# A change to a kernel

A Trainium2 kernel in raw Bass. Each change is traced through the code before it is run; then its result is given, and at the end why.

## The kernel

This version passes the check below. Parts that the changes do not touch are left out, as marked.

~~~python
from contextlib import ExitStack
import concourse.bass as bass
from concourse import mybir
F32 = mybir.dt.float32
F32R = mybir.dt.float32r
BF16 = mybir.dt.bfloat16
I32 = mybir.dt.int32
U32 = mybir.dt.uint32
ALU = mybir.AluOpType
ACT = mybir.ActivationFunctionType
AX = mybir.AxisListType
P = 128
HEADS = 12
ALPHA = 0.35
EPS = 1e-5
FOUR_THIRDS_DOWN = 1.3333332538604736
EXPONENT_BITS = 0x7F800000
HPU = 4
TILE_COLS = 32
PARTS = 3
PRODUCTS = 7
Q_PART = (0, 0, 0, 1, 1, 1, 2)
K_PART = (0, 1, 2, 0, 1, 2, 0)
Q_RUNS = ((0, 3, 0, 0), (3, 3, 1, 0), (6, 1, 2, 0))
K_RUNS = ((0, 3, 0, 1), (3, 3, 0, 1), (6, 1, 0, 0))
LEAD = 7
def decoder_layer(nc, x, emb, qkv_w, qkv_b, proj_w, proj_b, ffn_w1, ffn_b1, ffn_w2, out):
    BATCH, SEQ = x.shape
    C = emb.shape[1]
    F = ffn_w1.shape[0]
    HD = C // HEADS
    SCALE = float(HD) ** -0.5
    CH = C // 2
    CB = C - P
    WIDE = P + 2 * CB
    TT = SEQ // P
    NT = BATCH * TT
    GROUPS = HEADS // HPU
    STACK = PRODUCTS * HD
    ROWS = STACK + PARTS
    KT = TT
    FT = F // P
    UNIT_CH = HPU * HD
    UNITS = BATCH * GROUPS
    BLOCKS = (((0, 0), (0, 1)), ((1, 0), (1, 1)), ((0, 2), (1, 2)))
    QKT = len(BLOCKS)
    qk_parts = nc.dram_tensor("qk_parts", [BATCH, QKT, PARTS, P, SEQ], BF16, kind="Internal").ap()
    out_t = out.rearrange("b (p t) c -> b p t c", p=P)
    with ExitStack() as ctx:
        def sb(name, shape, dt=F32):
            return ctx.enter_context(nc.sbuf_tensor(name, shape, dt))
        def sem(name):
            return ctx.enter_context(nc.semaphore(name))
        ps = ctx.enter_context(nc.psum_tensor("ps", [P, 8, 512], F32))
        ids = sb("ids", [P, NT], I32)
        h = sb("h", [P, NT, C])
        z = sb("z", [P, 2, TT, WIDE])
        stats = sb("stats", [P, NT, 6])
        mv = sb("mv", [P, NT, 2])
        rstd = sb("rstd", [P, NT])
        minus_half = sb("minus_half", [P, TT])
        eps = sb("eps", [P, 1])
        root = sb("root", [P, NT])
        ident = sb("ident", [P, P])
        ident16 = sb("ident16", [P, P], BF16)
        prob = sb("prob", [P, KT, HPU, SEQ])
        def borrow(kt, at, *shape):
            room = prob[:, kt:kt + 2, :, :].rearrange("p k h n -> p (k h n)")
            return room[:, at:at + shape[0] * shape[1]].rearrange("p (a b) -> p a b", a=shape[0])
        wq_nat = borrow(0, 0, QKT, WIDE)
        w1_nat = borrow(0, QKT * WIDE, FT, WIDE)
        wv_nat = borrow(0, (QKT + FT) * WIDE, 2, WIDE)[0:CH]
        wp_nat = borrow(0, (QKT + FT + 2) * WIDE, 2, WIDE)[0:CH]
        qk32, rest = borrow(2, 0, QKT, SEQ), borrow(2, QKT * SEQ, QKT, SEQ)
        a_cur = borrow(0, 0, TT, WIDE)
        hid32 = borrow(0, TT * WIDE, 2, SEQ)
        qkvT = [sb(f"qkvT_{n}", [P, 2, 3 * C], F32R) for n in ("hi", "lo")]
        projT = [sb(f"projT_{n}", [P, 2, C], F32R) for n in ("hi", "lo")]
        w1T = [sb(f"w1T_{n}", [P, 2, F], F32R) for n in ("hi", "lo")]
        w2 = sb("w2", [P, FT, C])
        w2s = [sb(f"w2_{n}", [P, FT, C], F32R) for n in ("hi", "lo")]
        vbias = sb("vbias", [P, C])
        pbias = sb("pbias", [P, C])
        X = [[sb(f"X{i}_{n}", [P, SEQ], F32R) for n in ("hi", "lo", "both")] for i in range(2)]
        b1 = sb("b1", [P, FT])
        qkb = sb("qkb", [P, QKT])
        qkb_s = sb("qkb_s", [P, QKT])
        qk_scale = sb("qk_scale", [P, QKT])
        xT = sb("xT", [P, 2, BATCH * SEQ])
        attn = xT[:, :, :].rearrange("p a (b c) -> p (a b) c", c=UNIT_CH)[:, 0:UNITS * TT, :].rearrange(
            "p (u t) c -> p u t c", u=UNITS)
        xmax_b = sb("xmax_b", [P, 2, BATCH])
        xmax = sb("xmax", [P, 2])
        wmax_p = sb("wmax_p", [P, 2, 2])
        wmax = sb("wmax", [P, 2])
        powers = sb("powers", [P, 2, 2])
        xpow = sb("xpow", [P, 2])
        wpow = sb("wpow", [P, 2])
        raw = sb("raw", [P, 2])
        raw43 = sb("raw43", [P, 2])
        cs = sb("cs", [P, 2])
        inv = sb("inv", [P, 2])
        parts = sb("parts", [P, QKT, PARTS, SEQ], BF16)
        v_all = sb("v_all", [P, BATCH, KT, C])
        QS = [sb(f"QS{g}", [ROWS, HPU, SEQ], BF16) for g in range(GROUPS)]
        KS = [sb(f"KS{g}", [ROWS, HPU, SEQ], BF16) for g in range(GROUPS)]
        VU = [sb(f"VU{g}", [P, KT, HPU, TILE_COLS]) for g in range(GROUPS)]
        negmax = sb("negmax", [P, TT, HPU])
        negrest = sb("negrest", [P, TT, HPU])
        mparts = sb("mparts", [P, TT, PARTS, HPU], BF16)
        mrows = sb("mrows", [PARTS * HPU, SEQ], BF16)
        o_sb = sb("o_sb", [P, SEQ])
        rden = sb("rden", [P, TT, HPU])
        hid = [sb(f"hid_{n}", [P, FT, SEQ], F32R) for n in ("hi", "lo")]
        newton = sb("newton", [P, 3, NT])
        ids_in = sem("ids_in")
        gathered = [sem(f"gathered{b}") for b in range(BATCH)]
        wq_in, wp_in, w1_in, small_in, w2_in = (sem(n) for n in ("wq_in", "wp_in", "w1_in", "small_in", "w2_in"))
        consts = sem("consts")
        stats_done, aggr_done, rstd_steps, z_done = (sem(n) for n in ("stats_done", "aggr_done", "rstd_steps", "z_done"))
        root_done, wv_in = sem("root_done"), sem("wv_in")
        w_hi_done, w_lo_done, bias_added = sem("w_hi_done"), sem("w_lo_done"), sem("bias_added")
        wmax_steps, w2_hi_done, w2_lo_done, doubled = (sem(n) for n in ("wmax_steps", "w2_hi_done", "w2_lo_done", "doubled"))
        turned, untied = sem("turned"), sem("untied")
        xmax_steps, xmax_ready, wmax_ready = (sem(n) for n in ("xmax_steps", "xmax_ready", "wmax_ready"))
        xpow_ready, wpow_ready, cs_steps, w_scaled = (sem(n) for n in ("xpow_ready", "wpow_ready", "cs_steps", "w_scaled"))
        filled = sem("filled")
        qkb_ready = sem("qkb_ready")
        x_hi_done, x_lo_done, qk_mm, qk_taken, v_mm, v_taken = (sem(n) for n in ("x_hi_done", "x_lo_done", "qk_mm", "qk_taken", "v_mm", "v_taken"))
        hi_done, rest_done, mid_done, lo_done = (sem(n) for n in ("hi_done", "rest_done", "mid_done", "lo_done"))
        stored = [sem(f"stored{j}") for j in range(QKT)]
        qk_in = [sem(f"qk_in{g}") for g in range(GROUPS)]
        m_in = [sem(f"m_in{g}") for g in range(GROUPS)]
        vu_ready = sem("vu_ready")
        a_mm, a_read = sem("a_mm"), sem("a_read")
        m_parts, m_turned, m_taken = (sem(n) for n in ("m_parts", "m_turned", "m_taken"))
        b_mm, p_ready = sem("b_mm"), sem("p_ready")
        pv_done = sem("pv_done")
        o_taken, o_turned, rden_ready, attn_ready = (sem(n) for n in ("o_taken", "o_turned", "rden_ready", "attn_ready"))
        a_copied, a_turned, aT_hi, aT_lo, proj_mm, h1_ready = (sem(n) for n in ("a_copied", "a_turned", "aT_hi", "aT_lo", "proj_mm", "h1_ready"))
        stats2, aggr2, eps2, rstd2, z2_done, z_turned, zT_hi, zT_lo = (sem(n) for n in ("stats2", "aggr2", "eps2", "rstd2", "z2_done", "z_turned", "zT_hi", "zT_lo"))
        f1_mm, gelu_done, hid_hi, hid_lo, f2_mm, y_ready, y_out = (sem(n) for n in ("f1_mm", "gelu_done", "hid_hi", "hid_lo", "f2_mm", "y_ready", "y_out"))
        def nat(tile, rows, j, c):
            return tile[0:rows, j, c * P:(c + 1) * P]
        weight_jobs = [(wq_in, 96, [(nat(wq_nat, P, j, c), j * P) for j in range(QKT)], qkvT, c, 0) for c in range(2)]
        weight_jobs += [(wv_in, 16, [(nat(wv_nat, CH, j, c), c * C + j * CH) for c in range(2) for j in range(2)],
                         qkvT, None, 2 * C)]
# ... lines 148 to 151 left out
        JOB_COLS = 3 * P
        def job_views(n):
            _, _, _, dst, c, col = weight_jobs[n]
            bank = ps[:, 4 + n % 4, 0:JOB_COLS]
            if c is None:
                return (bank.rearrange("p (c n) -> p c n", c=2), *(d[:, :, col:col + C] for d in dst))
            return (bank, *(d[:, c, col:col + JOB_COLS] for d in dst))
        WJ = len(weight_jobs)
        PAIRS = HPU // 2
        Q_DMAS = 16 * (len(Q_RUNS) + len(K_RUNS))
        M_DMAS = 16 * PARTS
        EARLY = ((0,) * (QKT + TT), (0,) * (QKT + TT), (0, 0, 0, 0, 0, 1, 1), (3, 3, 3, 2, 2, 2, 2))
        def wait_apart(engine, semaphore, value):
            engine.wait_ge(semaphore, value)
            engine.sem_inc(passed, 1)
        passed = sem("passed")
        block = ctx.enter_context(nc.Block())
        @block.sync
        def _(sp):
            sp.dma_start(ids[:, :].rearrange("p (b t) -> p b t", t=TT), x.rearrange("b (p t) -> p b t", t=TT)).then_inc(ids_in, 16)
            for tile, halves in enumerate(BLOCKS):
                for half, (side, g) in enumerate(halves):
                    row = side * C + g * UNIT_CH
                    sp.dma_start(wq_nat[half * UNIT_CH:(half + 1) * UNIT_CH, tile, 0:C],
                                 qkv_w[row:row + UNIT_CH, :].rearrange("(h d) c -> d h c", d=HD)).then_inc(wq_in, 16)
            sp.dma_start(wv_nat[:, :, 0:C], qkv_w[2 * C:3 * C, :].rearrange("(j p) c -> p j c", p=CH)).then_inc(wv_in, 16)
            sp.dma_start(wp_nat[:, :, 0:C], proj_w.rearrange("(j p) c -> p j c", p=CH)).then_inc(wp_in, 16)
            sp.dma_start(w1_nat[:, :, 0:C], ffn_w1.rearrange("(j p) c -> p j c", p=P)).then_inc(w1_in, 16)
            for tile, halves in enumerate(BLOCKS):
                for half, (side, g) in enumerate(halves):
                    row = side * C + g * UNIT_CH
                    sp.dma_start(qkb[half * UNIT_CH:(half + 1) * UNIT_CH, tile:tile + 1],
                                 qkv_b[row:row + UNIT_CH].rearrange("(h d o) -> d h o", d=HD, o=1),
                                 allow_slow_non_contiguous=True).then_inc(small_in, 16)
            sp.dma_start(vbias[:, :], qkv_b[2 * C:3 * C].rearrange("(a c) -> a c", a=1).broadcast_to([P, C])).then_inc(small_in, 16)
            sp.dma_start(pbias[:, :], proj_b.rearrange("(a c) -> a c", a=1).broadcast_to([P, C])).then_inc(small_in, 16)
            sp.dma_start(b1[:, :], ffn_b1.rearrange("(j p) -> p j", p=P), allow_slow_non_contiguous=True).then_inc(small_in, 16)
            sp.dma_start(w2[:, :, :], ffn_w2.rearrange("(j p) c -> p j c", p=P)).then_inc(w2_in, 16)
            def store_parts(b, tiles=range(QKT)):
                for tile in tiles:
                    sp.wait_ge(lo_done, QKT * b + tile + 1)
                    sp.dma_start(qk_parts[b, tile].rearrange("n r s -> r n s"), parts[:, tile, :, :]).then_inc(stored[tile], 16)
            def load_unit(b, g):
                for to, side, (n, count, first, step) in [(QS[g], 0, run) for run in Q_RUNS] + [(KS[g], 1, run) for run in K_RUNS]:
                    tile, half = next((i, j) for i in range(QKT) for j in range(2) if BLOCKS[i][j] == (side, g))
                    rows = slice(half * UNIT_CH, (half + 1) * UNIT_CH)
                    last = first + (count if step else 1)
                    piece = qk_parts[bass.ds(b, 1), tile, first:last, rows, :].rearrange(
                        "o n (d h) s -> (o n) d (h s)", d=HD).broadcast_to([count, HD, HPU * SEQ])
                    sp.dma_start(to[n * HD:(n + count) * HD, :, :].rearrange("r h s -> r (h s)"), piece).then_inc(qk_in[g], 16)
            store_parts(0, (0, 1))
            sp.wait_ge(filled, 11)
            sp.wait_ge(stored[0], 16)
            sp.wait_ge(stored[1], 16)
            load_unit(0, 0)
            store_parts(0, (2,))
            store_parts(1)
            load_unit(0, 1)
            store_parts(2)
            sp.wait_ge(stored[2], 16)
            load_unit(0, 2)
            store_parts(3)
            for tile in range(QKT):
                sp.wait_ge(stored[tile], 16 * BATCH)
            with sp.Fori(1, BATCH) as b:
                for g in range(GROUPS):
                    sp.wait_ge(b_mm, PAIRS * KT * (GROUPS * (b - 1) + g + 1))
                    load_unit(b, g)
            with sp.Fori(0, BATCH) as b:
                sp.wait_ge(y_ready, 2 + 2 * b + 2)
                sp.dma_start(out_t[bass.ds(b, 1), :, :, :].rearrange("o p t c -> p (o t) c"),
                             h[:, bass.ds(TT * b, TT), :]).then_inc(y_out, 16)
            sp.wait_ge(y_out, 16 * BATCH)
        @block.gpsimd
        def _(gp):
            gp.wait_ge(ids_in, 16)
            def gather(b):
                for t in range(b * TT, (b + 1) * TT):
                    gp.indirect_dma_start(
                        out=h[:, t, :], out_offset=None, in_=emb[:, :],
                        in_offset=bass.IndirectOffsetOnAxis(ap=ids[:, t:t + 1], axis=0),
                    ).then_inc(gathered[b], 16)
            gather(0)
            gp.memset(ident[:, :], 0.0).then_inc(consts, 1)
            gp.memset(ident16[:, :], 0.0).then_inc(consts, 1)
            gp.wait_ge(consts, 2)
            for m in (ident, ident16):
                gp.affine_select(out=m[:, :], in_=m[:, :], compare_op=ALU.not_equal, fill=1.0,
                                 base=0, pattern=[[-1, P]], channel_multiplier=1).then_inc(consts, 1)
            gather(1)
            gather(2)
            gather(3)
            gp.wait_ge(wmax_ready, 1)
            gp.wait_ge(filled, 4)
            gp.tensor_tensor(wpow[:, :], wmax[:, :], powers[:, 1, :], ALU.pow).then_inc(wpow_ready, 1)
            gp.wait_ge(xmax_ready, 1)
            gp.tensor_tensor(xpow[:, :], xmax[:, :], powers[:, 0, :], ALU.pow).then_inc(xpow_ready, 1)
            for n in range(QKT * BATCH):
                tile = n % QKT
                gp.wait_ge(mid_done, n + 1)
                gp.tensor_tensor(parts[:, tile, 2, :], rest[:, tile, :], parts[:, tile, 1, :], ALU.subtract).then_inc(lo_done, 1)
            def copy_v(b, g):
                chs = slice(g * UNIT_CH, (g + 1) * UNIT_CH)
                gp.tensor_tensor(
                    VU[g][:, :, :, 0:HD],
                    v_all[:, bass.ds(b, 1), :, chs].rearrange("p o t (h c) -> p (o t) h c", c=HD),
                    vbias[:, chs].rearrange("p (h c) -> p h c", c=HD).unsqueeze(1).broadcast_to([P, KT, HPU, HD]),
                    ALU.add).then_inc(vu_ready, 1)
            gp.wait_ge(v_taken, TT * BATCH)
            gp.wait_ge(filled, 17)
            for g in range(GROUPS):
                copy_v(0, g)
            gp.wait_ge(z_done, 2 * NT)
            gp.tensor_tensor(h[:, :, :], h[:, :, :], pbias[:, :].unsqueeze(1).broadcast_to([P, NT, C]),
                             ALU.add).then_inc(bias_added, 1)
            gp.wait_ge(w2_in, 16)
            gp.tensor_copy(w2s[0][:, :, :], w2[:, :, :]).then_inc(w2_hi_done, 1)
            gp.wait_ge(w2_hi_done, 1)
            gp.tensor_tensor(w2s[1][:, :, :], w2[:, :, :], w2s[0][:, :, :].bitcast(F32), ALU.subtract).then_inc(w2_lo_done, 1)
            with gp.Fori(1, BATCH) as b:
                for g in range(GROUPS):
                    gp.wait_ge(pv_done, KT + KT * (GROUPS * (b - 1) + g + 1))
                    copy_v(b, g)
            def rstd_of(b):
                wait_apart(gp, aggr2, TT * b + TT)
                gp.tensor_scalar(rstd[:, 0:TT], mv[:, 0:TT, 1], EPS, None, ALU.add).then_inc(eps2, 1)
                gp.wait_ge(eps2, b + 1)
                gp.tensor_tensor(rstd[:, 0:TT], rstd[:, 0:TT], minus_half[:, 0:TT], ALU.pow).then_inc(rstd2, 1)
# ... lines 280 to 284 left out
        def _(act):
            def roots(b):
                here = slice(b * TT, (b + 1) * TT)
                act.wait_ge(aggr_done, TT * (b + 1))
                act.activation(root[:, here], mv[:, here, 1], ACT.Sqrt, bias=eps[:, 0:1]).then_inc(root_done, 1)
            act.wait_ge(filled, 1)
            for n in range(WJ):
# ... lines 292 to 295 left out
            for b in range(BATCH):
                if b + 1 < BATCH:
                    roots(b + 1)
                for k in (2 * b, 2 * b + 1):
                    act.wait_ge(turned, WJ + k + 1)
                    act.activation(xT[:, k % 2, b * SEQ:(b + 1) * SEQ], ps[:, k % 4, :], ACT.Copy).then_inc(untied, 1)
            act.wait_ge(qkb_ready, 1)
            act.wait_ge(filled, 17)
            def smooth_hi(b):
                if b >= 2:
                    act.wait_ge(v_mm, TT * (b - 1))
                for c, to in ((0, X[b % 2][0]), (1, X[b % 2][2])):
                    act.activation(to[:, :], xT[:, c, b * SEQ:(b + 1) * SEQ], ACT.Copy,
                                   scale=inv[:, c:c + 1]).then_inc(x_hi_done, 1)
            def max_rows(b, g, first=False):
                act.wait_ge(m_turned, GROUPS * b + g + 1)
                if not first:
                    before = (b, g - 1) if g else (b - 1, GROUPS - 1)
                    act.wait_ge(m_in[before[1]], M_DMAS * (before[0] + 1))
                act.activation(mrows[:, :], ps[0:PARTS * HPU, 7, :].bitcast(BF16)[:, 0:SEQ],
                               ACT.Copy).then_inc(m_taken, 1)
                act.wait_ge(m_taken, GROUPS * b + g + 1)
                for n in range(PARTS):
                    act.dma_start(QS[g][STACK + n:STACK + n + 1, :, :], mrows[n * HPU:(n + 1) * HPU, :]).then_inc(m_in[g], 16)
            def qkv_out(b, first=False):
                for tile in range(QKT):
                    act.wait_ge(qk_mm, QKT * b + tile + 1)
                    if not first:
                        act.wait_ge(lo_done, QKT * (b - 1) + tile + 1)
                        act.wait_ge(stored[tile], 16 * b)
                    act.activation(qk32[:, tile, :], ps[:, 2 + tile, :], ACT.Identity, bias=qkb_s[:, tile:tile + 1],
                                   scale=qk_scale[:, tile:tile + 1]).then_inc(qk_taken, 1)
                    act.activation(parts[:, tile, 0, :], ps[:, 2 + tile, :], ACT.Identity, bias=qkb_s[:, tile:tile + 1],
                                   scale=qk_scale[:, tile:tile + 1]).then_inc(hi_done, 1)
                for t in range(TT):
                    act.wait_ge(v_mm, TT * b + t + 1)
                    act.activation(v_all[:, b, t, :], ps[:, 5 + t % 3, 0:C], ACT.Copy).then_inc(v_taken, 1)
            act.wait_ge(cs_steps, 5)
            smooth_hi(0)
            for b in range(BATCH):
                if b + 1 < BATCH:
                    smooth_hi(b + 1)
                qkv_out(b, first=b == 0)
            max_rows(0, 0, first=True)
            def exps(step, kt):
                for pair in range(PAIRS):
                    act.wait_ge(b_mm, PAIRS * step + pair + 1)
                    if pair == 0:
                        act.wait_ge(pv_done, step + 1)
                    act.activation(prob[:, kt, 2 * pair:2 * pair + 2, :],
                                   ps[:, 2 + 2 * pair:4 + 2 * pair, :], ACT.Exp).then_inc(p_ready, 1)
            def out_copy(unit):
                act.wait_ge(pv_done, KT + KT * (unit + 1))
                act.wait_ge(o_turned, 1 + unit)
                act.activation(o_sb[:, :], ps[:, 6, :], ACT.Copy).then_inc(o_taken, 1)
            exps(0, 0)
            def unit_exps(b, g, last=False):
                unit = GROUPS * b + g
                exps(KT * unit + 1, 1)
                exps(KT * unit + 2, 2)
                if not last:
                    nb, ng = (b, g + 1) if g + 1 < GROUPS else (b + 1, 0)
                    max_rows(nb, ng)
                exps(KT * unit + 3, 3)
                if not last:
                    exps(KT * unit + 4, 0)
                out_copy(unit)
# ... lines 363 to 367 left out
            def copy_attn(b):
                rows = attn[:, bass.ds(GROUPS * b, GROUPS), :, :].rearrange("p g t c -> p t g c")
                act.activation(a_cur[:, :, 0:P].rearrange("p t (g c) -> p t g c", g=2), rows[:, :, 0:2, :],
                               ACT.Copy).then_inc(a_copied, 1)
                act.activation(a_cur[:, :, P:WIDE].rearrange("p t (g c) -> p t g c", g=2),
                               rows[:, :, 2:3, :].broadcast_to([P, TT, 2, CB]), ACT.Copy).then_inc(a_copied, 1)
            def high(b, buffer, ready, done):
                for c, to in ((0, buffer[0]), (1, buffer[2])):
                    act.wait_ge(ready, 2 * b + c + 1)
                    act.activation(to[:, :], ps[:, c, :], ACT.Copy).then_inc(done, 1)
            def gelus(b):
                for m in range(FT):
                    act.wait_ge(f1_mm, FT * b + m + 1)
                    act.wait_ge(hid_lo, FT * b + m + 1)
                    act.activation(hid32[:, m % 2, :], ps[:, 4 + m % 2, :], ACT.Gelu, bias=b1[:, m:m + 1]).then_inc(gelu_done, 1)
            def act_batch(b, last=False):
                high(b + 1, X[0], a_turned, aT_hi)
                gelus(b)
                if not last:
                    copy_attn(b + 2)
                high(b + 1, X[1], z_turned, zT_hi)
# ... lines 389 to 398 left out
        def _(dve):
# ... lines 400 to 414 left out
            for tile, loaded, count in ((wq_nat, wq_in, 96), (wv_nat, wv_in, 16), (wp_nat, wp_in, 16), (w1_nat, w1_in, 16)):
                dve.wait_ge(loaded, count)
                dve.tensor_copy(tile[:, :, C:WIDE], tile[:, :, P:C]).then_inc(doubled, 1)
            def normal(to, rows, t, done):
                dve.tensor_scalar(to[:, 0:P], rows[:, 0:P], mv[:, t, 0:1], rstd[:, t:t + 1],
                                  ALU.subtract, ALU.mult).then_inc(done, 1)
                dve.tensor_scalar(to[:, P:WIDE].rearrange("p (a c) -> p a c", a=2),
                                  rows[:, P:C].unsqueeze(1).broadcast_to([P, 2, CB]), mv[:, t, 0:1], rstd[:, t:t + 1],
                                  ALU.subtract, ALU.mult).then_inc(done, 1)
            def low_weights(n):
                bank, hi, lo = job_views(n)
                dve.wait_ge(w_hi_done, n + 1)
                if n < 2:
                    dve.tensor_reduce(wmax_p[:, 0, n:n + 1], bank, AX.X, ALU.max,
                                      apply_absolute_value=True).then_inc(wmax_steps, 1)
                if n == 2:
                    dve.tensor_reduce(wmax_p[:, 1, :], bank, AX.X, ALU.max,
                                      apply_absolute_value=True).then_inc(wmax_steps, 1)
                dve.tensor_tensor(lo, bank, hi.bitcast(F32), ALU.subtract).then_inc(w_lo_done, 1)
            def largest(b):
                dve.wait_ge(untied, 2 * (b + 1))
                dve.tensor_reduce(xmax_b[:, :, b], xT[:, :, b * SEQ:(b + 1) * SEQ], AX.X, ALU.max,
                                  apply_absolute_value=True).then_inc(xmax_steps, 1)
            for n in range(WJ):
                low_weights(n)
            for b in range(BATCH):
# ... lines 441 to 464 left out
                if b == 0:
                    dve.wait_ge(wmax_steps, 3)
                    dve.tensor_tensor(wmax[:, :], wmax_p[:, 0, :], wmax_p[:, 1, :], ALU.max).then_inc(wmax_ready, 1)
                    dve.wait_ge(small_in, 16 * 9)
                    dve.tensor_tensor(qkb_s[:, :], qkb[:, :], qk_scale[:, :], ALU.mult).then_inc(qkb_ready, 1)
                else:
                    largest(b - 1)
# ... lines 472 to 485 left out
            def row_maximum(n, head, t):
                dve.wait_ge(a_mm, n + 1)
                dve.tensor_reduce(negmax[:, t, head:head + 1], ps[:, t % 2, :], AX.X, ALU.max,
                                  negate=True).then_inc(a_read, 1)
            def split_maximum(unit):
                dve.wait_ge(a_read, HPU * TT * (unit + 1))
                if not (isinstance(unit, int) and unit == 0):
                    dve.wait_ge(m_turned, unit)
                dve.tensor_copy(mparts[:, :, 0, :], negmax[:, :, :]).then_inc(m_parts, 1)
                dve.wait_ge(m_parts, 4 * unit + 1)
                dve.tensor_tensor(negrest[:, :, :], negmax[:, :, :], mparts[:, :, 0, :], ALU.subtract).then_inc(m_parts, 1)
                dve.wait_ge(m_parts, 4 * unit + 2)
                dve.tensor_copy(mparts[:, :, 1, :], negrest[:, :, :]).then_inc(m_parts, 1)
                dve.wait_ge(m_parts, 4 * unit + 3)
                dve.tensor_tensor(mparts[:, :, 2, :], negrest[:, :, :], mparts[:, :, 1, :], ALU.subtract).then_inc(m_parts, 1)
            def smooth_lo(b):
                hi, lo, both = X[b % 2]
                tokens = slice(b * SEQ, (b + 1) * SEQ)
                dve.wait_ge(x_hi_done, 2 * b + 1)
                dve.scalar_tensor_tensor(lo[:, :], xT[:, 0, tokens], inv[:, 0:1], hi[:, :].bitcast(F32),
                                         ALU.mult, ALU.subtract).then_inc(x_lo_done, 1)
                dve.wait_ge(x_hi_done, 2 * b + 2)
                dve.scalar_tensor_tensor(both[CB:P, :], xT[CB:P, 1, tokens], inv[CB:P, 1:2],
                                         both[CB:P, :].bitcast(F32), ALU.mult, ALU.subtract).then_inc(x_lo_done, 1)
            for c in range(2):
                for part in qkvT:
                    dve.tensor_scalar(part[:, c, :], part[:, c, :].bitcast(F32), cs[:, c:c + 1], None,
                                      ALU.mult).then_inc(w_scaled, 1)
                if c == 0:
                    smooth_lo(0)
            def split(b, tile):
                n = QKT * b + tile + 1
                dve.wait_ge(qk_taken, n)
                dve.wait_ge(hi_done, n)
                dve.tensor_tensor(rest[:, tile, :], qk32[:, tile, :], parts[:, tile, 0, :], ALU.subtract).then_inc(rest_done, 1)
                dve.wait_ge(rest_done, n)
                dve.tensor_copy(parts[:, tile, 1, :], rest[:, tile, :]).then_inc(mid_done, 1)
            def chunk_maximum(chunk):
                for t in range(TT):
                    row_maximum(TT * chunk + t, chunk % HPU, t)
            def early_maxima(n, count):
                for i in range(n, n + count):
                    row_maximum(i, i // TT % HPU, i % TT)
                    if i == HPU * TT - 1:
                        split_maximum(0)
                return n + count
            early = 0
            for b in range(BATCH):
                if b + 1 < BATCH:
                    smooth_lo(b + 1)
                for tile in range(QKT):
                    split(b, tile)
                    early = early_maxima(early, EARLY[b][tile])
                early = early_maxima(early, sum(EARLY[b][QKT:]))
            early_maxima(early, LEAD * TT - early)
            def normalise(unit):
                o = ps[:, 7, :].rearrange("p (t h c) -> p t h c", t=TT, h=HPU)
                dve.wait_ge(o_turned, 1 + unit + 1)
                dve.reciprocal(rden[:, :, :], o[:, :, :, HD:HD + 1].rearrange("p t h o -> p t (h o)")).then_inc(rden_ready, 1)
                dve.wait_ge(rden_ready, unit + 1)
                dve.tensor_tensor(
                    attn[:, bass.ds(unit, 1), :, :].rearrange("p o t (h d) -> p (o t) h d", d=HD), o[:, :, :, 0:HD],
                    rden[:, :, :].unsqueeze(3).broadcast_to([P, TT, HPU, HD]), ALU.mult).then_inc(attn_ready, 1)
# ... lines 549 to 556 left out
            normalise(UNITS - 1)
            def low(b, buffer, hi_done, done):
                hi, lo, both = buffer
                dve.wait_ge(hi_done, 2 * b + 1)
                dve.tensor_tensor(lo[:, :], ps[:, 0, :], hi[:, :].bitcast(F32), ALU.subtract).then_inc(done, 1)
                dve.wait_ge(hi_done, 2 * b + 2)
                dve.tensor_tensor(both[CB:P, :], ps[CB:P, 1, :], both[CB:P, :].bitcast(F32),
                                  ALU.subtract).then_inc(done, 1)
            def residual_and_norm(b):
                for i in range(2):
                    rows = h[:, bass.ds(TT * b + 2 * i, 2), :]
                    dve.wait_ge(proj_mm, 2 * b + i + 1)
                    dve.tensor_tensor(rows, ps[:, 2 + i, :].rearrange("p (t c) -> p t c", t=2)[:, :, 0:C], rows,
                                      ALU.add).then_inc(h1_ready, 1)
                wait_apart(dve, h1_ready, 2 * b + 2)
# ... lines 572 to 579 left out
            def split_hidden(b):
                for m in range(FT):
                    dve.wait_ge(gelu_done, FT * b + m + 1)
                    dve.tensor_copy(hid[0][:, m, :], hid32[:, m % 2, :]).then_inc(hid_hi, 1)
                    dve.wait_ge(hid_hi, FT * b + m + 1)
                    dve.tensor_tensor(hid[1][:, m, :], hid32[:, m % 2, :], hid[0][:, m, :].bitcast(F32),
                                      ALU.subtract).then_inc(hid_lo, 1)
            def result(b, i):
                rows = h[:, bass.ds(TT * b + 2 * i, 2), :]
                dve.wait_ge(f2_mm, 2 * b + i + 1)
                dve.tensor_tensor(rows, ps[:, 6 + i, :].rearrange("p (t c) -> p t c", t=2)[:, :, 0:C], rows,
                                  ALU.add).then_inc(y_ready, 1)
            dve.wait_ge(bias_added, 1)
# ... lines 593 to 606 left out
        def _(pe):
# ... lines 608 to 622 left out
            for b in range(BATCH):
                pe.wait_ge(z_done, 2 * TT * (b + 1))
                for c in range(2):
# ... lines 626 to 628 left out
                    for t in range(TT):
                        last = pe.transpose(ps[:, k % 4, t * P:(t + 1) * P],
                                            z[:, b % 2, t, c * P:(c + 1) * P], ident[:, :])
                    last.then_inc(turned, 1)
            def scores_for_max(b, g, head, chunk, tiles, first=False):
                if head == 0 and 0 in tiles:
                    pe.wait_ge(qk_in[g], Q_DMAS * (b + 1))
                for t in tiles:
                    if not (first and t < 2):
                        pe.wait_ge(a_read, TT * chunk + t - 1)
                    mm(ps[:, t % 2, :], QS[g][0:STACK, head, t * P:(t + 1) * P], KS[g][0:STACK, head, :],
                       start=True, stop=True).then_inc(a_mm, 1)
            def turn_max(unit):
                pe.wait_ge(m_parts, 4 * unit + 4)
                pe.wait_ge(attn_ready, 1 if isinstance(unit, int) and unit == 0 else unit)
                for t in range(TT):
                    last = pe.transpose(ps[0:PARTS * HPU, 7, :].bitcast(BF16)[:, t * P:(t + 1) * P],
                                        mparts[:, t, :, :].rearrange("p a h -> p (a h)"), ident16[:, :])
                last.then_inc(m_turned, 1)
            def scores(b, g, kt, step, pairs=range(PAIRS), first=False):
                if kt == 0 and 0 in pairs:
                    pe.wait_ge(m_in[g], M_DMAS * (b + 1))
                for pair in pairs:
                    if not first:
                        pe.wait_ge(p_ready, PAIRS * (step - 1) + pair + 1)
                    for head in (2 * pair, 2 * pair + 1):
                        last = mm(ps[:, 2 + head, :], KS[g][:, head, kt * P:(kt + 1) * P], QS[g][:, head, :],
                                  start=True, stop=True)
                    last.then_inc(b_mm, 1)
            def weigh(unit, g, kt, first=False):
                pe.wait_ge(p_ready, PAIRS * (KT * unit + kt + 1))
                if kt == 0:
                    pe.wait_ge(vu_ready, unit + 1)
                    pe.wait_ge(o_taken, unit)
                for head in range(HPU):
                    last = mm(ps[head * TILE_COLS:(head + 1) * TILE_COLS, 6, :], VU[g][:, kt, head, :],
                              prob[:, kt, head, :], start=kt == 0, stop=kt == KT - 1)
                last.then_inc(pv_done, 1)
            def turn_out(unit, final=False):
                pe.wait_ge(o_taken, unit + 1)
                pe.wait_ge(m_taken, unit + 2 - final)
                pe.wait_ge(attn_ready, 1 + unit)
                for t in range(TT):
                    last = pe.transpose(ps[:, 7, t * P:(t + 1) * P], o_sb[:, t * P:(t + 1) * P], ident[:, :])
                last.then_inc(o_turned, 1)
            def at(b, g, steps):
                return b + (g + steps) // GROUPS, (g + steps) % GROUPS
            def chunk(b, g, ahead, tiles=range(TT), first=False):
                nb, ng = at(b, g, ahead // HPU)
                if isinstance(nb, int) and nb >= BATCH:
                    return
                scores_for_max(nb, ng, ahead % HPU, HPU * (GROUPS * b + g) + ahead, tiles, first)
# ... lines 681 to 693 left out
            def unit_steps(b, g):
                unit = GROUPS * b + g
                final = isinstance(b, int) and unit == UNITS - 1
                for kt in range(1, KT):
                    step(b, g, kt)
                if not final:
                    nb, ng = at(b, g, 1)
                    step(nb, ng, 0)
                turn_out(unit, final)
            WX = ((0, 0, 0), (0, 0, 1), (1, 0, 0), (0, 1, 2), (1, 1, 2))
            pe.wait_ge(untied, 2 * BATCH)
            pe.wait_ge(w_lo_done, WJ)
            def early_banks(n, count):
                for i in range(n, n + count):
                    chunk(0, 0, i // TT, (i % TT,), first=i < TT)
                return n + count
            early = 0
            for b in range(BATCH):
                for tile in range(QKT):
                    if b:
                        pe.wait_ge(hi_done, QKT * (b - 1) + tile + 1)
                    cols = slice(tile * P, (tile + 1) * P)
                    for i, (w, c, n) in enumerate(WX):
                        if tile == 0 and i in (0, 1, 3):
                            if b == 0:
                                pe.wait_ge(w_scaled, (1, 2, None, 4)[i])
                            pe.wait_ge(x_hi_done, 2 * b + 1) if i == 0 else pe.wait_ge(x_lo_done, 2 * b + (i + 1) // 2)
                        last = mm(ps[:, 2 + tile, :], qkvT[w][:, c, cols], X[b % 2][n][:, :],
                                  start=i == 0, stop=i == 4)
                    last.then_inc(qk_mm, 1)
                    early = early_banks(early, EARLY[b][tile])
                for t in range(TT):
                    n = TT * b + t
                    if n >= 3:
                        before = n - 3 if t >= 3 else TT * (b - 1) + (t if t else 3)
                        pe.wait_ge(v_taken, before + 1)
                    tok = slice(t * P, (t + 1) * P)
                    for i, (w, c, x_part) in enumerate(WX):
                        last = mm(ps[:, 5 + t % 3, 0:C], X[b % 2][x_part][:, tok], qkvT[w][:, c, 2 * C:3 * C],
                                  start=i == 0, stop=i == 4)
                    last.then_inc(v_mm, 1)
                    early = early_banks(early, EARLY[b][QKT + t])
            pe.wait_ge(v_taken, TT * (BATCH - 1) + 3)
            turn_max(0)
            early_banks(early, LEAD * TT - early)
            pe.wait_ge(hi_done, QKT * BATCH)
            pe.wait_ge(v_taken, TT * BATCH)
            pe.wait_ge(filled, 11)
            scores(0, 0, 0, 0, first=True)
            step(0, 0, 0)
            with pe.Fori(0, BATCH - 1) as b:
                for g in range(GROUPS):
                    unit_steps(b, g)
            for g in range(GROUPS):
                unit_steps(BATCH - 1, g)
            def turn(rows, done):
                for c in range(2):
                    for t in range(TT):
                        last = pe.transpose(ps[:, c, t * P:(t + 1) * P], rows[:, t, c * P:(c + 1) * P], ident[:, :])
                    last.then_inc(done, 1)
            def turn_attn(b):
                pe.wait_ge(a_copied, 2 * b + 2)
                if not (isinstance(b, int) and b == 0):
                    pe.wait_ge(zT_lo, 2 * b)
                turn(a_cur, a_turned)
            def turn_z(b):
                pe.wait_ge(z2_done, 2 * TT * (b + 1))
                turn(z[:, 0, :, :], z_turned)
            def project(b):
                pe.wait_ge(aT_lo, 2 * b + 2)
                for t in range(TT):
                    for i, (w, c, n) in enumerate(WX):
                        last = mm(ps[:, 2 + t // 2, (t % 2) * 256:(t % 2) * 256 + C],
                                  X[0][n][:, t * P:(t + 1) * P], projT[w][:, c, :], start=i == 0, stop=i == 4)
                    if t % 2:
                        last.then_inc(proj_mm, 1)
            def ffn1(b):
                pe.wait_ge(zT_lo, 2 * b + 2)
                for m in range(FT):
                    if m >= 2:
                        pe.wait_ge(gelu_done, FT * b + m - 1)
                    for i, (w, c, n) in enumerate(WX):
                        last = mm(ps[:, 4 + m % 2, :], w1T[w][:, c, m * P:(m + 1) * P], X[1][n][:, :],
                                  start=i == 0, stop=i == 4)
                    last.then_inc(f1_mm, 1)
            def ffn2(b):
                pe.wait_ge(hid_lo, 2 + FT * (b + 1))
                pe.wait_ge(y_ready, 2 + 2 * b)
                for t in range(TT):
                    for w, n in ((0, 0), (0, 1), (1, 0)):
                        for m in range(FT):
                            last = mm(ps[:, 6 + t // 2, (t % 2) * 256:(t % 2) * 256 + C],
                                      hid[n][:, m, t * P:(t + 1) * P], w2s[w][:, m, :],
                                      start=m + n + w == 0, stop=m == FT - 1 and w == 1)
                    if t % 2:
                        last.then_inc(f2_mm, 1)
# ... lines 790 to 801 left out
_INS = ['x', 'L0_tok_weight', 'L0_attn_qkv_weight', 'L0_attn_qkv_bias', 'L0_attn_proj_weight', 'L0_attn_proj_bias',
        'L0_ffn_in_weight', 'L0_ffn_in_bias', 'L0_ffn_out_weight']
def kernel(**inputs):
# ... lines 805 to 810 left out
    for name in _INS:
        a = _np.ascontiguousarray(inputs[name])
        arrays[f"in_{name}_dram"] = a
        args.append(nc.dram_tensor(f"in_{name}_dram", a.shape, _mybir.dt.from_np(a.dtype), kind="ExternalInput").ap())
    shape = (*inputs['x'].shape, inputs['L0_tok_weight'].shape[1])
    args.append(nc.dram_tensor("out_0_dram", shape, _mybir.dt.float32, kind="ExternalOutput").ap())
# ... lines 817 to 820 left out
~~~

## The check

Each version is built for the chip and then run in the instruction-level simulator with its race detector on. The run must end, and the outputs must be finite and agree with the reference within bounds. A version can fail by a data race, a semaphore race, a deadlock, NaN or inf, wrong values, a read of memory that it has not written, or a refusal by the build. The simulator fills memory that was never written with NaN and refuses most reads of bytes that still belong to an earlier tile. The race detector takes semaphore waits and drains, with what follows from them, as order. Queue order serves between TensorE's matmuls and transposes, except in the row-tile case below; on another engine it does not order a compute instruction's write after an earlier compute instruction's read, whatever the distance. It also counts as data races, when nothing orders them, two engines on one PSUM bank and 32-partition quadrant, reads included; two matmuls from different row tiles of one tiling mode into one bank and quadrant; and two Pool instructions in which different Q7 cores both read or both write the same 16 partitions, the cores being counted from each operand's start partition. A wait on an engine's compute instruction covers its earlier compute instructions. Most reads of SBUF or PSUM bytes last written under another tensor's name are refused, padding included.

## Change 1, to the kernel above

~~~diff
--- before.py
+++ after.py
@@ -72,8 +72,6 @@
         wv_nat = borrow(0, (QKT + FT) * WIDE, 2, WIDE)[0:CH]
         wp_nat = borrow(0, (QKT + FT + 2) * WIDE, 2, WIDE)[0:CH]
         qk32, rest = borrow(2, 0, QKT, SEQ), borrow(2, QKT * SEQ, QKT, SEQ)
-        a_cur = borrow(0, 0, TT, WIDE)
-        hid32 = borrow(0, TT * WIDE, 2, SEQ)
         qkvT = [sb(f"qkvT_{n}", [P, 2, 3 * C], F32R) for n in ("hi", "lo")]
         projT = [sb(f"projT_{n}", [P, 2, C], F32R) for n in ("hi", "lo")]
         w1T = [sb(f"w1T_{n}", [P, 2, F], F32R) for n in ("hi", "lo")]
@@ -100,7 +98,10 @@
         raw43 = sb("raw43", [P, 2])
         cs = sb("cs", [P, 2])
         inv = sb("inv", [P, 2])
-        parts = sb("parts", [P, QKT, PARTS, SEQ], BF16)
+        parts = sb("parts", [P, 2, QKT, PARTS, SEQ], BF16)
+        room = parts[:, :, :, :, :].rearrange("p a b c n -> p (a b c n)").bitcast(F32)
+        a_cur = room[:, 0:TT * WIDE].rearrange("p (t c) -> p t c", t=TT)
+        hid32 = room[:, TT * WIDE:TT * WIDE + 2 * SEQ].rearrange("p (m n) -> p m n", m=2)
         v_all = sb("v_all", [P, BATCH, KT, C])
         QS = [sb(f"QS{g}", [ROWS, HPU, SEQ], BF16) for g in range(GROUPS)]
         KS = [sb(f"KS{g}", [ROWS, HPU, SEQ], BF16) for g in range(GROUPS)]
@@ -109,7 +110,7 @@
         negrest = sb("negrest", [P, TT, HPU])
         mparts = sb("mparts", [P, TT, PARTS, HPU], BF16)
         mrows = sb("mrows", [PARTS * HPU, SEQ], BF16)
-        o_sb = sb("o_sb", [P, SEQ])
+        o_sb = z[:, 1, 0:2, :].rearrange("p t c -> p (t c)")
         rden = sb("rden", [P, TT, HPU])
         hid = [sb(f"hid_{n}", [P, FT, SEQ], F32R) for n in ("hi", "lo")]
         newton = sb("newton", [P, 3, NT])
@@ -128,7 +129,7 @@
         qkb_ready = sem("qkb_ready")
         x_hi_done, x_lo_done, qk_mm, qk_taken, v_mm, v_taken = (sem(n) for n in ("x_hi_done", "x_lo_done", "qk_mm", "qk_taken", "v_mm", "v_taken"))
         hi_done, rest_done, mid_done, lo_done = (sem(n) for n in ("hi_done", "rest_done", "mid_done", "lo_done"))
-        stored = [sem(f"stored{j}") for j in range(QKT)]
+        stored = [[sem(f"stored{i}_{j}") for j in range(QKT)] for i in range(2)]
         qk_in = [sem(f"qk_in{g}") for g in range(GROUPS)]
         m_in = [sem(f"m_in{g}") for g in range(GROUPS)]
         vu_ready = sem("vu_ready")
@@ -190,7 +191,7 @@
             def store_parts(b, tiles=range(QKT)):
                 for tile in tiles:
                     sp.wait_ge(lo_done, QKT * b + tile + 1)
-                    sp.dma_start(qk_parts[b, tile].rearrange("n r s -> r n s"), parts[:, tile, :, :]).then_inc(stored[tile], 16)
+                    sp.dma_start(qk_parts[b, tile].rearrange("n r s -> r n s"), parts[:, b % 2, tile, :, :]).then_inc(stored[b % 2][tile], 16)
             def load_unit(b, g):
                 for to, side, (n, count, first, step) in [(QS[g], 0, run) for run in Q_RUNS] + [(KS[g], 1, run) for run in K_RUNS]:
                     tile, half = next((i, j) for i in range(QKT) for j in range(2) if BLOCKS[i][j] == (side, g))
@@ -201,18 +202,19 @@
                     sp.dma_start(to[n * HD:(n + count) * HD, :, :].rearrange("r h s -> r (h s)"), piece).then_inc(qk_in[g], 16)
             store_parts(0, (0, 1))
             sp.wait_ge(filled, 11)
-            sp.wait_ge(stored[0], 16)
-            sp.wait_ge(stored[1], 16)
+            sp.wait_ge(stored[0][0], 16)
+            sp.wait_ge(stored[0][1], 16)
             load_unit(0, 0)
             store_parts(0, (2,))
             store_parts(1)
             load_unit(0, 1)
             store_parts(2)
-            sp.wait_ge(stored[2], 16)
+            sp.wait_ge(stored[0][2], 16)
             load_unit(0, 2)
             store_parts(3)
             for tile in range(QKT):
-                sp.wait_ge(stored[tile], 16 * BATCH)
+                for buffer in stored:
+                    sp.wait_ge(buffer[tile], 16 * BATCH // 2)
             with sp.Fori(1, BATCH) as b:
                 for g in range(GROUPS):
                     sp.wait_ge(b_mm, PAIRS * KT * (GROUPS * (b - 1) + g + 1))
@@ -247,9 +249,9 @@
             gp.wait_ge(xmax_ready, 1)
             gp.tensor_tensor(xpow[:, :], xmax[:, :], powers[:, 0, :], ALU.pow).then_inc(xpow_ready, 1)
             for n in range(QKT * BATCH):
-                tile = n % QKT
+                b, tile = n // QKT, n % QKT
                 gp.wait_ge(mid_done, n + 1)
-                gp.tensor_tensor(parts[:, tile, 2, :], rest[:, tile, :], parts[:, tile, 1, :], ALU.subtract).then_inc(lo_done, 1)
+                gp.tensor_tensor(parts[:, b % 2, tile, 2, :], rest[:, tile, :], parts[:, b % 2, tile, 1, :], ALU.subtract).then_inc(lo_done, 1)
             def copy_v(b, g):
                 chs = slice(g * UNIT_CH, (g + 1) * UNIT_CH)
                 gp.tensor_tensor(
@@ -322,10 +324,11 @@
                     act.wait_ge(qk_mm, QKT * b + tile + 1)
                     if not first:
                         act.wait_ge(lo_done, QKT * (b - 1) + tile + 1)
-                        act.wait_ge(stored[tile], 16 * b)
+                    if b >= 2:
+                        act.wait_ge(stored[b % 2][tile], 16 * (b // 2))
                     act.activation(qk32[:, tile, :], ps[:, 2 + tile, :], ACT.Identity, bias=qkb_s[:, tile:tile + 1],
                                    scale=qk_scale[:, tile:tile + 1]).then_inc(qk_taken, 1)
-                    act.activation(parts[:, tile, 0, :], ps[:, 2 + tile, :], ACT.Identity, bias=qkb_s[:, tile:tile + 1],
+                    act.activation(parts[:, b % 2, tile, 0, :], ps[:, 2 + tile, :], ACT.Identity, bias=qkb_s[:, tile:tile + 1],
                                    scale=qk_scale[:, tile:tile + 1]).then_inc(hi_done, 1)
                 for t in range(TT):
                     act.wait_ge(v_mm, TT * b + t + 1)
@@ -517,9 +520,9 @@
                 n = QKT * b + tile + 1
                 dve.wait_ge(qk_taken, n)
                 dve.wait_ge(hi_done, n)
-                dve.tensor_tensor(rest[:, tile, :], qk32[:, tile, :], parts[:, tile, 0, :], ALU.subtract).then_inc(rest_done, 1)
+                dve.tensor_tensor(rest[:, tile, :], qk32[:, tile, :], parts[:, b % 2, tile, 0, :], ALU.subtract).then_inc(rest_done, 1)
                 dve.wait_ge(rest_done, n)
-                dve.tensor_copy(parts[:, tile, 1, :], rest[:, tile, :]).then_inc(mid_done, 1)
+                dve.tensor_copy(parts[:, b % 2, tile, 1, :], rest[:, tile, :]).then_inc(mid_done, 1)
             def chunk_maximum(chunk):
                 for t in range(TT):
                     row_maximum(TT * chunk + t, chunk % HPU, t)
@@ -707,7 +710,7 @@
                 for i in range(n, n + count):
                     chunk(0, 0, i // TT, (i % TT,), first=i < TT)
                 return n + count
-            early = 0
+            early, due = 0, 0
             for b in range(BATCH):
                 for tile in range(QKT):
                     if b:
@@ -721,7 +724,7 @@
                         last = mm(ps[:, 2 + tile, :], qkvT[w][:, c, cols], X[b % 2][n][:, :],
                                   start=i == 0, stop=i == 4)
                     last.then_inc(qk_mm, 1)
-                    early = early_banks(early, EARLY[b][tile])
+                    early, due = early_banks(early, due), EARLY[b][tile]
                 for t in range(TT):
                     n = TT * b + t
                     if n >= 3:
@@ -732,7 +735,7 @@
                         last = mm(ps[:, 5 + t % 3, 0:C], X[b % 2][x_part][:, tok], qkvT[w][:, c, 2 * C:3 * C],
                                   start=i == 0, stop=i == 4)
                     last.then_inc(v_mm, 1)
-                    early = early_banks(early, EARLY[b][QKT + t])
+                    early, due = early_banks(early, due), EARLY[b][QKT + t]
             pe.wait_ge(v_taken, TT * (BATCH - 1) + 3)
             turn_max(0)
             early_banks(early, LEAD * TT - early)
~~~

### Trace

1. Hunks in order.
- `a_cur` and `hid32` leave `prob`.
- `parts` gains a leading dimension of 2, and `room` is its F32 view, holding `a_cur` and `hid32`.
- `o_sb` becomes `z[:, 1, 0:2, :]`.
- `stored` becomes 2 x 3 semaphores.
- `store_parts`, the Pool subtract, `qkv_out` and `split` index by `b % 2`.
- The ACT wait on `stored` starts at b = 2.
- PE issues early banks one stage later, through `due`.

2. Shapes. `BLOCKS` with two `UNIT_CH` halves per 128 rows gives HD = 16, C = 192, CB = 64, WIDE = 256. One bank holds SEQ = 512, so TT = 4, and `EARLY` has four rows for BATCH = 4. F is not printed; 768 (4C, FT = 6) is assumed.

3. Space, bytes per partition. The change adds 9216 and removes 2048, a net 7168.
- `ids` to `root`: 64+12288+8192+384+128+64+16+4+64 = 21204.
- Identities 768: 21972. `prob` 32768: 54740.
- `qkvT` 9216, `projT` 3072, `w1T` 12288: 79316.
- `w2` 4608, `w2s` 9216, the two biases 1536: 94676.
- `X` 12288, `b1` and the qk scalars 60: 107024. `xT` 16384: 123408. `xmax_b` to `inv` 128: 123536.
- `parts` 18432, `v_all` 12288, `QS` 12288, `KS` 12288, `VU` 6144: 184976.
- `negmax`, `negrest`, `mparts`, `mrows`, `rden` 1312: 186288. `hid` 24576, `newton` 192: 211056.

The Trainium skill (SBUF) gives about 208 KiB usable. Rounding each small tensor to 32 bytes adds 336, giving 211392 and leaving about 1400. It fits, narrowly, at that F.

4. Views. `parts` per partition is 2*3*3*512 = 9216 bf16, or 4608 F32. `a_cur` takes 0..1023 and `hid32` 1024..2047, bytes 0..8191, all inside buffer 0 (9216 bytes). `o_sb` is 2*256 = 512 contiguous F32, exactly SEQ. All are SBUF operands with aligned starts. Semaphores go from 92 to 95.

5. Is `parts` safe without the wait at b = 1? Batch 1 writes buffer 1, never used before. At b = 2 ACT waits `stored[0][tile]` >= 16, batch 0's store. At b = 3 it waits `stored[1][tile]` >= 16, batch 1's. DVE and Pool write slots 1 and 2 only behind `hi_done` and `mid_done`, which follow ACT's wait, so the DMA reads are covered too. `qk32` and `rest` stay single, and their guard `lo_done >= QKT*(b-1)+tile+1` remains: Pool's read of `rest` for b-1 precedes ACT's `hi_done`, hence DVE's write.

6. Can different increments meet one `stored` wait? SP waits `stored[0][2]` >= 16 after `store_parts(2)` has issued a second increment source. That store needs `lo_done` 9, which follows ACT's batch 2 wait of `stored[0][2]` >= 16. Batch 0's full 16 therefore lands before batch 2's DMA is issued. The b = 3 stores follow `stored[1][tile]` >= 16 likewise. The final values are two stores of 16 each, matching `16 * BATCH // 2` = 32.

7. Do the loads still see stored data? `load_unit(0, 0)` and `(0, 1)` use tiles 0 and 1, waited through `stored[0][0]` and `stored[0][1]`. Unit 2 uses tile 2, waited. Batches 1..3 follow the six waits at 32.

8. First write of `a_cur` and `hid32` against batch 2's store reading buffer 0. ACT itself only waited for 16. A longer chain exists: SP waits all at 32, then issues `load_unit(1, g)`; PE waits `qk_in[g]` >= 2*Q_DMAS before batch 1 score tiles; these lead through `a_mm`, DVE, `m_parts` and `turn_max` to `m_turned`, which ACT waits for in `max_rows(1, ...)`. Attention output of the last units is later on ACT than that. Pool and DVE reads of buffer 0 precede `lo_done`, hence the stores. Call sites of `copy_attn` are left out, but `high` waits `a_turned` before `copy_attn(b + 2)` rewrites `a_cur`, and `gelus` keeps its `hid_lo` wait. Leaving `prob` only removes overlaps.

9. `o_sb` over `z[:, 1]`. Its earlier users are the DVE normalisation of batches 1 and 3 and PE's transposes. ACT waited `turned` >= WJ + 8 before any `out_copy`, covering both. Later, `turn_z` reads `z[:, 0]`; the writer inside `residual_and_norm` is partly left out, and nothing printed reads `z[:, 1]` then. `out_copy` writes all 512 columns before `turn_out` reads them, and waits `o_turned >= 1 + unit` before rewriting.

10. `due` on PE, counted by hand. Old counts: b = 2 gives 0,0,0,0,0,1,1; b = 3 gives 3,3,3,2,2,2,2. New: i = 0 after b2 t3; i = 1 after b3 tile 0; 2..4 after tile 1; 5..7 after tile 2; 8..10 after t0; 11, 12 after t1; 13, 14 after t2; 15, 16 after t3. `early` is 17, and the last `due` of 2 is absorbed by `LEAD * TT - early` = 11, so all 28 are issued.

11. Deadlock between DVE and PE? DVE order is unchanged.
- It runs maxima 0 and 1 after `split(2, 2)`. Maximum 1 needs `a_mm` 2, now behind b3 tile 0's matmuls. Those need `x_lo_done` 7 and 8, from `smooth_lo(3)`, issued by DVE before `split(2, 0)`; `x_hi_done` 7, whose ACT wait is `v_mm` 8; and `hi_done` 7. None needs maximum 1.
- Maxima 2..4 follow `split(3, 0)`. PE reaches i = 2..4 after tile 1, needing `hi_done` 8, and i = 4 waits `a_read` 3, maximum 2, which needs only `qk_mm` 10.
- Maxima 5..7 follow `split(3, 1)`, needing `qk_mm` 11. i = 7 waits `a_read` 6, maximum 5, supplied by i = 5.
- Maxima 8..10 follow `split(3, 2)`. PE's t0 needs `v_taken` 12, batch 2's, from ACT. i = 10 waits `a_read` 9, fed by i = 8.
- t3 needs `v_taken` 13. ACT's batch 3 tiles wait on `qk_mm` 10..12, on `lo_done` 7..9 and on stores, not directly on maxima.

12. `turn_max(0)` comes before the remaining banks and needs `m_parts` 4, so maxima 0..15. PE has issued 0..16 by then, one tile of slack. i = 16 is unit 1 head 0 and waits `qk_in[1]`; SP loads that unit right after `store_parts(1)`. Its `a_read` 15 is maximum 14. Bank 7 is still freed by `v_taken` 15. Banks 0 and 1 stay guarded by `a_read`, and the first two by `untied` 8.

13. Weighing. No hazard stands. The riskiest new access is ACT's write of `a_cur` over buffer 0 while batch 2's store could still read it; SP's wait `buffer[tile], 16 * BATCH // 2` followed by `qk_in` closes it. Residual doubt lies in the narrow space total at an assumed F and in the unseen lines. The forecast is a pass.

Verdict before the run: it passes the check (chance of passing: 86 in 100).

### Result

The version passed the check.

## Why change 1 passed

A near version failed with a semaphore race:

~~~text
SemaphoreRace: Activation (I-524) waits for semaphore $147 stored2 >= 16, which can be met by SP (I-86) (incremented it to 16) and also by SP (I-92) (incremented it to 32): on hardware the wait may pass after either.
~~~

From that version to this one:

~~~diff
--- before.py
+++ after.py
@@ -130,5 +130,5 @@
         x_hi_done, x_lo_done, qk_mm, qk_taken, v_mm, v_taken = (sem(n) for n in ("x_hi_done", "x_lo_done", "qk_mm", "qk_taken", "v_mm", "v_taken"))
         hi_done, rest_done, mid_done, lo_done = (sem(n) for n in ("hi_done", "rest_done", "mid_done", "lo_done"))
-        stored = [sem(f"stored{j}") for j in range(QKT)]
+        stored = [[sem(f"stored{i}_{j}") for j in range(QKT)] for i in range(2)]
         qk_in = [sem(f"qk_in{g}") for g in range(GROUPS)]
         m_in = [sem(f"m_in{g}") for g in range(GROUPS)]
@@ -192,5 +192,5 @@
                 for tile in tiles:
                     sp.wait_ge(lo_done, QKT * b + tile + 1)
-                    sp.dma_start(qk_parts[b, tile].rearrange("n r s -> r n s"), parts[:, b % 2, tile, :, :]).then_inc(stored[tile], 16)
+                    sp.dma_start(qk_parts[b, tile].rearrange("n r s -> r n s"), parts[:, b % 2, tile, :, :]).then_inc(stored[b % 2][tile], 16)
             def load_unit(b, g):
                 for to, side, (n, count, first, step) in [(QS[g], 0, run) for run in Q_RUNS] + [(KS[g], 1, run) for run in K_RUNS]:
@@ -203,6 +203,6 @@
             store_parts(0, (0, 1))
             sp.wait_ge(filled, 11)
-            sp.wait_ge(stored[0], 16)
-            sp.wait_ge(stored[1], 16)
+            sp.wait_ge(stored[0][0], 16)
+            sp.wait_ge(stored[0][1], 16)
             load_unit(0, 0)
             store_parts(0, (2,))
@@ -210,9 +210,10 @@
             load_unit(0, 1)
             store_parts(2)
-            sp.wait_ge(stored[2], 16)
+            sp.wait_ge(stored[0][2], 16)
             load_unit(0, 2)
             store_parts(3)
             for tile in range(QKT):
-                sp.wait_ge(stored[tile], 16 * BATCH)
+                for buffer in stored:
+                    sp.wait_ge(buffer[tile], 16 * BATCH // 2)
             with sp.Fori(1, BATCH) as b:
                 for g in range(GROUPS):
@@ -325,5 +326,5 @@
                         act.wait_ge(lo_done, QKT * (b - 1) + tile + 1)
                     if b >= 2:
-                        act.wait_ge(stored[tile], 16 * (b - 1))
+                        act.wait_ge(stored[b % 2][tile], 16 * (b // 2))
                     act.activation(qk32[:, tile, :], ps[:, 2 + tile, :], ACT.Identity, bias=qkb_s[:, tile:tile + 1],
                                    scale=qk_scale[:, tile:tile + 1]).then_inc(qk_taken, 1)
~~~

The easiest place to break was ACT's reuse of a `parts` buffer. With two buffers, ACT no longer waits at b = 1, so batch 0's and batch 1's stores of one tile can be in flight together.

In the near version both stores incremented one `stored[tile]`. The message shows the result: ACT (I-524) waits for `stored2 >= 16`, which I-86 (to 16) or I-92 (to 32) can meet. These are likely the tile 2 stores of batches 0 and 1. Tiles 0 and 1 had SP waits for 16 before `store_parts(1)`; tile 2 had none.

The Trainium skill's DMA page gives the rule: a DMA's engines finish independently, so with two DMAs on one semaphore, early increments of the later one can fill the count. ACT could then overwrite bytes that batch 0's store still reads.

Here `.then_inc(stored[b % 2][tile], 16)` separates the two. ACT's `act.wait_ge(stored[b % 2][tile], 16 * (b // 2))` waits for 16 at b = 2 from batch 0 alone, and at b = 3 from batch 1 alone. The next store on either semaphore needs `lo_done` of its own batch, which follows that ACT wait through `hi_done` and `mid_done`. SP's last waits for 32 per semaphore match two stores each.

On a chip. No chip run of this version is shown, and a pass in the simulator leaves that open.

The trace in hindsight. The forecast was right. Step 6 decided it: it asks whether different increments can meet one `stored` wait and closes it through `lo_done`; step 5 closes the reuse of the bytes.

Step 4 is false in "Semaphores go from 92 to 95": the printed declarations count 89 before and 92 after. Step 11 is false in "maximum 2, which needs only `qk_mm` 10": it also waits for `a_mm` 3, which PE's i = 2 supplies just before i = 4, so there is still no cycle.

Step 3 rests on a guessed F; the pass settles that the kernel fits, not the value of F. Steps 8 and 9 rest partly on left-out lines (the calls of `copy_attn`, the writer of `z`); the pass settles those doubts for the checker.

To carry over. When a DMA source buffer is doubled and the wait between successive stores goes, check that each buffer has its own completion semaphore and that the next DMA on it is issued only after the wait for the previous one.
